# A change to a kernel

A Trainium2 kernel in raw Bass. Each change is traced through the code before it is run; then its result is given, and at the end why.

## The kernel

This version passes the check below. Parts that the changes do not touch are left out, as marked.

~~~python
import math
from contextlib import ExitStack
import concourse.bass as bass
from concourse import mybir
FP32 = mybir.dt.float32
FP32R = mybir.dt.float32r
BF16 = mybir.dt.bfloat16
INT32 = mybir.dt.int32
ALU = mybir.AluOpType
ACT = mybir.ActivationFunctionType
AX = mybir.AxisListType
def gnn_kernel(
# ... lines 13 to 25 left out
):
    N, D = x.shape
    DA = w1.shape[0]
    STEPS = u1T.shape[1]
    P = 128
    T = N // P
    BI = adjT.shape[3]
    NB = N // BI
    TB = BI // P
    JT = N // P
    UNIT = 1024
    NU = N // UNIT
    UB = TB * NU
    MU = JT // 2
# ... lines 40 to 51 left out
    LN_EPS = 1e-5
# ... lines 53 to 61 left out
    PAIRS = NB // 2
# ... lines 63 to 70 left out
    with ctx:
# ... lines 72 to 79 left out
        cut_dram = [nc.dram_tensor(f"cut_dram{s}", [N, 1], FP32, kind="Internal").ap() for s in range(STEPS)]
# ... lines 81 to 83 left out
        xn = sb("xn", [P, T, D])
# ... lines 85 to 97 left out
        oT = sb("oT", [D, BI])
        yn = sb("yn", [P, TB, D])
        t1 = sb("t1", [P, TB, D])
        t2 = sb("t2", [P, TB, D])
# ... lines 102 to 105 left out
        u_sb = sb("u_sb", [D, 2, STEPS, D])
        gain = sb("gain", [P, D])
        shift = sb("shift", [P, D])
        ident = sb("ident", [P, P])
        ones = sb("ones", [P, P])
        before = sb("before", [P, P])
# ... lines 112 to 137 left out
        norm = sb("norm", [P, T])
# ... lines 139 to 208 left out
        parts = sb("parts", [P, TB, 6])
        moments = sb("moments", [P, TB, 2])
        nmean = sb("nmean", [P, TB])
        offset = sb("offset", [P, TB])
        var = sb("var", [P, TB])
        rstd = sb("rstd", [P, TB])
        power = sb("power", [P, TB])
# ... lines 216 to 225 left out
        ZT = TB // 2
# ... lines 227 to 235 left out
        psL = [pb(f"psL{b}", [P, UNIT]) for b in range(3)]
        psO = pb("psO", [P, BI])
        psT = pb("psT", [P, TB, D])
# ... lines 239 to 249 left out
        chain_v = sem("chain_v")
# ... lines 251 to 253 left out
        stored = sem("stored")
# ... lines 255 to 279 left out
        S = [step_sems(s) for s in range(STEPS)]
# ... lines 281 to 313 left out
        def sweep_slots():
            order = []
            for i in range(NB):
                for u in range(MU):
                    order.append(("mix", i * MU + u))
                    if i % 2 == 0 and i // 2 < PAIRS - 2 and PREP_LOGITS <= u < PREP_LOGITS + NU:
                        order.append(("tile", i // 2, u - PREP_LOGITS))
            order += [("tile", PAIRS - 2, n) for n in range(NU)]
            return {use: w for w, use in enumerate(order)}
# ... lines 323 to 328 stand in the diff
            return (1, 0, 1, 0, 0)[c]
        def sorted_views(s):
            return [flat[:, 0:TB * TOPS[s]].rearrange("p (t k) -> p t k", k=TOPS[s]) for flat in (
                top_sb, rel_prob[:, 0], rel_prob[:, 1], cum_keep[:, 0], cum_keep[:, 1])]
        def features(s):
            return xn if s == 0 else xa
        def flows(s):
            return xn if s == 0 else xf
        @block.sync
        def _(sp):
# ... lines 339 to 349 left out
            for s in range(STEPS):
                g = S[s]
                def rank_store(i):
                    sp.wait_ge(g["st_cut"], i + 1)
                    rows = bass.ds(i * TB, TB)
                    over = g["cut_late"] if s > 0 and i >= EARLY else g["cut_out"]
                    with nc.allow_non_contiguous_dma(reason="cuts go out in row order"):
                        sp.dma_start(cut_dram[s][bass.ds(i * BI, BI), :].rearrange("(t p) o -> p (t o)", p=P),
                                     ncut[:, rows]).then_inc(over, 16)
                        if s > 0:
                            sp.dma_start(ref_dram.rearrange("(p t) o -> p (t o)", p=P)[:, rows],
                                         ncut[:, rows]).then_inc(over, 16)
                        for dst, src in ((norm_dram, norm), (top_dram, top_exp)):
                            sp.dma_start(dst[s].rearrange("(p t) o -> p (t o)", p=P)[:, rows],
                                         src[:, rows]).then_inc(over, 16)
# ... lines 365 to 374 left out
                def flow_load(n):
                    if n >= RING:
                        sp.wait_ge(g["adj_used"], n - RING + 1)
                    sp.dma_start(adj_in[:, n % RING], adjT[n // PARTS, :, bass.ds(n % PARTS * JQ, JQ), :]).then_inc(g["adj_in"][n % RING], 16)
# ... lines 379 to 399 left out
                def mix_loads(i, first):
                    if not first:
                        sp.wait_ge(g["cut_used"], i)
                    rows = cut_dram[s].rearrange("n o -> o n")[:, bass.ds(i * BI, BI)]
                    sp.dma_start(cutA[DA:DA + 1, :], rows).then_inc(g["cut_in"], 16)
                    sp.dma_start(cutA[DA + 1:DA + 2, :], rows).then_inc(g["cut_in"], 16)
                    sp.dma_start(cutB[DA + 1:DA + 2, :], rows).then_inc(g["cut_in"], 16)
                if s == 0:
                    sp.wait_ge(g["h_done"], 1)
                    sp.dma_start(norm[:], norm_dram[s].rearrange("(p t) o -> p (t o)", p=P)).then_inc(g["norm_in"], 16)
                    def mix_store(i):
                        sp.wait_ge(g["m_y_sb"], i + 1)
                        sp.dma_start(xa_dram[bass.ds(i * BI, BI), :].rearrange("(t p) d -> p t d", p=P),
                                     xa[:, bass.ds(i * TB, TB), :]).then_inc(g["xa_out"], 16)
                    def natural_loads(i, first):
                        for t in range(TB):
# ... lines 416 to 418 left out
                            sp.dma_start(natural[:, t % 2], adj[bass.ds((i * TB + t) * P, P), :]).then_inc(g["nat_in"][t % 2], 16)
# ... lines 420 to 430 left out
                else:
                    sp.wait_ge(g["counted"], 1)
                    sweeps = sp.value_load(count[0:1, 0:1], min_val=1, max_val=SWEEPS)
                    def pair_loads(r, i):
                        if i % 2 == 1:
                            sp.wait_ge(g["cut_used"], r * NB + i)
                        else:
                            p = i // 2
                            sp.wait_ge(g["h_out"], r * (PT * 32) + (p + 1) * 32)
                            tiles_ = slice(p * 2 * TB, (p + 1) * 2 * TB)
# ... lines 441 to 449 stand in the diff
                        for i in range(1, NB - 1):
# ... lines 451 to 458 stand in the diff
            n = 0
            def link(ins):
                nonlocal n
                n += 1
                ins.then_inc(pool_c, 1)
                pool.wait_ge(pool_c, n)
            link(nc.gpsimd.memset(fresh[:], NONE))
            pool.sem_inc(ready, 1)
# ... lines 467 to 487 left out
            pool.sem_inc(ready, 1)
            for s in range(STEPS):
# ... lines 490 to 497 left out
                def add_self(i):
                    pool.wait_ge(g["adj_in"][i % RING], adj_loads(s, i, i))
                    pool.sem_inc(met, 1)
# ... lines 501 to 504 left out
                def add_x(i, h):
                    pool.wait_ge(g["r_zo_sb"], 2 * i + h + 1)
                    pool.sem_inc(met, 1)
                    rows = slice(i * TB + h * ZT, i * TB + (h + 1) * ZT)
                    nc.gpsimd.tensor_tensor(t2[:, 0:ZT, :], t2[:, 0:ZT, :], xn[:, rows, :], ALU.add).then_inc(g["r_zx_sb"], 1)
                def gather_tile(r, c):
                    if c >= 2:
                        pool.wait_ge(g["h_out"], r * (PT * 32) + (c if c == PT + 1 else c - 1) * 32)
                    tile_list(r, c)
                    tile_fetch(r, c)
                def tile_list(r, c):
                    st = tile_slot(c)
                    pool.dma_start(gids[:, st, :], list_dram[s][bass.ds(r * (PT * P) + c * P, P), :]).then_inc(g["h_gid"], 16)
                def tile_fetch(r, c):
                    st = tile_slot(c)
                    pool.wait_ge(g["h_gid"], r * (PT * 16) + (c + 1) * 16)
                    pool.sem_inc(met, 1)
# ... lines 522 to 569 left out
                if s == 0:
                    tiles = pool.value_load(count[0:1, 0:1], min_val=1, max_val=T)
                    def gather(n):
                        pool.dma_start(gid[:], list_dram[s][bass.ds(n * P, P), :]).then_inc(g["h_gid"], 16)
                        pool.wait_ge(g["h_gid"], n * 16 + 16)
                        pool.sem_inc(met, 1)
# ... lines 576 to 586 left out
                    def kept_copies(n):
                        pool.wait_ge(g["h_x"], n * 48 + 48)
                        pool.wait_ge(g["h_mass"], n * 16 + 16)
                        pool.sem_inc(met, 1)
# ... lines 591 to 599 left out
                    with pool.Fori(0, tiles) as c:
                        pool.wait_ge(g["h_xt"], c + 1)
                        pool.wait_ge(g["h_exp"], c * NU + NU)
                        pool.sem_inc(met, 1)
# ... lines 604 to 608 left out
                        pool.sem_inc(met, 1)
# ... lines 610 to 617 left out
                    pool.sem_inc(g["h_done"], 1)
                    add_self(NB - 1)
                else:
                    sweeps = pool.value_load(count[0:1, 0:1], min_val=1, max_val=SWEEPS)
                    def tile_store(r, c):
                        st = tile_slot(c)
                        pool.wait_ge(g["h_cut"], r * PT + c + 1)
                        pool.wait_ge(g["h_norm"], r * PT + c + 1)
                        fetched = c + 2 if c < PT else c + 1
                        pool.wait_ge(g["h_ref"], r * (PT * 48) + fetched * 48)
                        pool.sem_inc(met, 1)
# ... lines 629 to 633 left out
                            in_=hnorms[:, st:st + 1], in_offset=None, bounds_check=N - 1, oob_is_err=False).then_inc(g["h_out"], 16)
                    chain = [0]
                    def chained(ins):
                        chain[0] += 1
# ... lines 638 to 656 stand in the diff
                    with pool.Fori(0, sweeps) as r:
                        pool.sem_clear(chain_p)
                        chain[0] = 0
                        for p in range(PAIRS):
                            if p < PAIRS - 2:
                                gather_tile(r, p + 2)
                            elif p == PAIRS - 1:
                                gather_tile(r, PT + 1)
                            if p > 0:
                                scaled(r, 2 * p - 1)
# ... lines 667 to 673 stand in the diff
            nc.tensor.matmul(psQ[:, 0:DA], w1_sb[:], w2T_sb[:], start=True, stop=True).then_inc(w_ps, 1)
            pe.wait_ge(w_sb, 1)
            pe.wait_ge(ready, 2)
            for s in range(STEPS):
                g = S[s]
                xs, fs = features(s), flows(s)
                def k_unit(of, u):
                    for hb in range(2):
                        last = nc.tensor.matmul(psL[k_bank(u)][:, hb * BI:(hb + 1) * BI], wk[:],
                                                xaT[:, (2 * u + hb) * BI:(2 * u + hb + 1) * BI], start=True, stop=True)
# ... lines 684 to 711 left out
                def mix_to_rows(i):
                    pe.wait_ge(g["m_o_sb"], i + 1)
# ... lines 714 to 794 left out
                def tile_rows(r, c):
                    pe.wait_ge(g["h_x"], r * (PT * 16) + (c + 1) * 16)
                    nc.tensor.transpose(psT[:, 0, :], xgs[:, tile_slot(c), :], ident[:]).then_inc(g["h_xt"], 1)
                def tile_q(r, c):
                    pe.wait_ge(g["h_xts"], r * PT + c + 1)
                    nc.tensor.matmul(psQ[:, 0:P], wq[:], xgT[:], start=True, stop=True).then_inc(g["h_q"], 1)
                def tile_logits(r, c, n, bank):
                    if n == 0:
                        pe.wait_ge(g["h_qlo"], r * PT + c + 1)
                    for hb in range(2):
                        cc = (n * 2 + hb) * BI
                        o = psL[bank][:, hb * BI:(hb + 1) * BI]
                        nc.tensor.matmul(o, hqA, kA[:, cc:cc + BI], start=True, stop=False)
                        last = nc.tensor.matmul(o, hqB[0:DA + 2, :], kB[0:DA + 2, cc:cc + BI], start=False, stop=True)
                    last.then_inc(g["slot_full"], 1)
# ... lines 810 to 820 left out
                else:
# ... lines 822 to 824 left out
                    for n in range(NU):
                        if n >= 3:
                            pe.wait_ge(g["slot_read"], n - 2)
# ... lines 828 to 838 left out
                if s == 0:
                    tiles = pe.value_load(count[0:1, 0:1], min_val=1, max_val=T)
                    def prepare_q(n):
                        pe.wait_ge(g["h_x"], n * 48 + 48)
                        nc.tensor.transpose(psT[:, 0, :], xg[:], ident[:]).then_inc(g["h_xt"], 1)
                        pe.wait_ge(g["h_xts"], n + 1)
                        nc.tensor.matmul(psQ[:, 0:P], wq[:], oT[:, 0:P], start=True, stop=True).then_inc(g["h_q"], 1)
                        pe.wait_ge(g["h_qlo"], n + 1)
# ... lines 847 to 876 left out
                    def mix_block(i, prev, more):
# ... lines 878 to 888 left out
                        for u in range(MU):
                            logits(u)
                            if u >= LAG:
                                if u == LAG and prev is not None:
                                    pe.wait_ge(g["m_o_sb"], i)
# ... lines 894 to 910 left out
                    def weigh(i, u):
# ... lines 912 to 916 left out
                        last.then_inc(g["mixed"], 1)
# ... lines 918 to 936 left out
                    mix_back(NB - 1)
                else:
                    sweeps = pe.value_load(count[0:1, 0:1], min_val=1, max_val=SWEEPS)
                    def tile_flag(r, c):
# ... lines 941 to 947 stand in the diff
                        w = SLOT["mix", i * MU + u]
                        slot_free(r, w)
                        for hb in range(2):
                            j = 2 * u + hb
                            o = psL[w % 3][:, hb * BI:(hb + 1) * BI]
                            nc.tensor.matmul(o, kA[:, j * P:(j + 1) * P], mqA(i), start=True, stop=False)
                            last = nc.tensor.matmul(o, kB[:, j * P:(j + 1) * P], mqB(i, slice(0, DA + 2)),
                                                    start=False, stop=True)
                        last.then_inc(g["slot_full"], 1)
# ... lines 957 to 963 stand in the diff
                            last = nc.tensor.matmul(psO[:], xs[:, j, :], kept_unit(n)[:, hb * BI:(hb + 1) * BI],
# ... lines 965 to 972 stand in the diff
                        p, c = i // 2, i // 2 + 2
                        ahead = i % 2 == 0 and p < PAIRS - 2
                        pe.wait_ge(g["m_q_lo"], r * NB + i + 1)
                        for u in range(MU):
                            mix_logits(r, i, u)
                            if ahead and PREP_LOGITS <= u < PREP_LOGITS + NU:
                                w = SLOT["tile", p, u - PREP_LOGITS]
                                slot_free(r, w)
                                tile_logits(r, c, u - PREP_LOGITS, w % 3)
                            if i * MU + u >= LAG1:
                                weigh_unit(r, i * MU + u - LAG1)
                            if u == 3 and i % 2 == 1 and p < PT:
                                tile_flag(r, p + 1)
                            if u == 5 and i > 0:
                                if i % 2 == 1 and p < PT:
                                    pe.wait_ge(g["h_read"], r * PT + p + 2)
                                mix_last(r, i - 1)
                            if u == PREP_ROWS and ahead:
                                if i > 0:
                                    pe.wait_ge(g["m_z_add"], r * NB + i)
# ... lines 993 to 995 left out
                            if u == 10 and i < NB - 1:
                                if i > 0:
                                    pe.wait_ge(g["m_z_add"], r * NB + i)
                                mix_q(r, i + 1)
# ... lines 1000 to 1025 stand in the diff
            nc.scalar.copy(wq[:, 0:DA], psQ[:, 0:DA])
            nc.scalar.copy(wq[:, DA:P], psQ[:, 0:DA]).then_inc(w_sb, 1)
            for s in range(STEPS):
                g = S[s]
                top, rel, prob, cum, keep = sorted_views(s)
                def k_hi(of, u):
                    act.wait_ge(of["k_ps"], u + 1)
                    nc.scalar.copy(kA[:, u * UNIT:(u + 1) * UNIT], psL[k_bank(u)][:]).then_inc(of["k_act"], 1)
                def q_hi(ps, sb_, i, first=0, last=TB):
                    act.wait_ge(ps, i + 1)
                    nc.scalar.copy(qA[:, first * P:last * P], psQ[:, first * P:last * P]).then_inc(sb_, 1)
                def rank_o_copy(i):
                    act.wait_ge(g["adj_used"], i * PARTS + PARTS)
                    nc.scalar.copy(flowT[:, i * BI:(i + 1) * BI] if s == 0 else oT[:], psO[:]).then_inc(g["r_o_sb"], 1)
                def rows_copy(i):
                    act.wait_ge(g["r_n_ps"], i + 1)
                    nc.scalar.copy(xf[:, i * TB:(i + 1) * TB, :], psT[:]).then_inc(g["r_n_sb"], 1)
                def other_copy(i, h):
# ... lines 1044 to 1046 left out
                    nc.scalar.copy(t2[:, 0:ZT, :], z_pair[:, :, 1, :]).then_inc(g["r_zo_sb"], 1)
                def mix_o_copy(i):
                    act.wait_ge(g["mixed"], i * MU + MU)
                    nc.scalar.copy(oT[:], psO[:]).then_inc(g["m_o_sb"], 1)
                def xaT_copy(i):
                    act.wait_ge(g["m_yt_ps"], i + 1)
                    nc.scalar.copy(xaT[:, cols(i)], psQ).then_inc(g["m_yt_sb"], 1)
                def add_rows(i, n):
                    t, q = n // 4, n % 4
                    if q % 2 == 0:
                        act.wait_ge(g["nat_in"][t % 2], i * (TB * 8) + 16 * (t // 2 + 1))
                        piece = natural[:, t % 2, q * NAT:(q + 1) * NAT]
                        nc.scalar.activation(piece, piece, ACT.Copy,
                                             accum_out=rowsum[:, bass.ds(i * TB + t, 1), q]).then_inc(g["sum_act"], 1)
# ... lines 1061 to 1064 left out
                def stats_half(i):
                    act.wait_ge(g["st_half"], i + 1)
                    nc.scalar.activation(top_exp[:, i * TB:(i + 1) * TB], top_rel[:], ACT.Exp)
                    nc.scalar.activation(ehalf[:], half[:], ACT.Exp, scale=-0.5).then_inc(g["st_ehalf"], 1)
                def rank_block(i, prev, more, turn):
                    for t in range(TB):
                        for u in range(NU):
# ... lines 1072 to 1076 left out
                            nc.scalar.activation(ps[:], ps[:], ACT.Exp, bias=umax[:, bass.ds(i * UB + k, 1)],
                                                 scale=1.0, accum_out=usum[:, bass.ds(i * UB + k, 1)]).then_inc(g["r_exp_done"], 1)
# ... lines 1079 to 1093 left out
                def tile_rows_copy(r, c):
                    act.wait_ge(g["h_xt"], r * PT + c + 1)
                    nc.scalar.copy(xgT[:], psT[:, 0, :]).then_inc(g["h_xts"], 1)
                def tile_q_hi(r, c):
                    act.wait_ge(g["h_q"], r * PT + c + 1)
                    nc.scalar.copy(hqA, psQ[:, 0:P]).then_inc(g["h_qhi"], 1)
                def tile_exp(r, c, n, bank, ready_at):
                    if n == 0:
                        act.wait_ge(g["h_ref"], r * (PT * 48) + (c + 1) * 48)
                    act.wait_ge(g["slot_full"], ready_at)
                    st = tile_slot(c)
                    nc.scalar.activation(rowexp[:, st, n * UNIT:(n + 1) * UNIT], psL[bank][:], ACT.Exp,
                                         bias=hrefs[:, st:st + 1], scale=1.0,
                                         accum_out=hsum[:, st, n:n + 1]).then_inc(g["slot_read"], 1)
# ... lines 1108 to 1133 left out
                if s == 0:
                    tiles = act.value_load(count[0:1, 0:1], min_val=1, max_val=T)
                    def prepare_q(n):
                        act.wait_ge(g["h_xt"], n + 1)
                        nc.scalar.copy(oT[:, 0:P], psT[:, 0, :]).then_inc(g["h_xts"], 1)
                        act.wait_ge(g["h_q"], n + 1)
                        nc.scalar.copy(qA[:, 0:P], psQ[:, 0:P]).then_inc(g["h_qhi"], 1)
                    def prepare_exp(n):
                        act.wait_ge(g["h_x"], n * 48 + 48)
                        turn = n % 2
                        for u in range(NU):
                            act.wait_ge(g["h_l"], n * NU + u + 1)
                            nc.scalar.activation(first_exp[:, u * UNIT:(u + 1) * UNIT],
                                                 psL[u % 3][:], ACT.Exp, bias=href[:], scale=1.0,
                                                 accum_out=hsum[:, bass.ds(turn, 1), u]).then_inc(g["h_exp"], 1)
# ... lines 1149 to 1152 left out
                    with act.Fori(0, tiles) as c:
# ... lines 1154 to 1157 left out
                        nc.scalar.activation(hcut[:], hlog[:], ACT.Identity, bias=href_out[:], scale=-1.0).then_inc(g["h_cut"], 1)
                        prepare_q(c + 1)
                        prepare_exp(c + 1)
                    def mix_block(i, prev, more):
                        for u in range(MU):
# ... lines 1163 to 1165 left out
                            nc.scalar.activation(eraw[:, u % 2, :], psL[buffer(u, MU)][:], ACT.Exp).then_inc(g["m_exp_done"], 1)
# ... lines 1167 to 1178 left out
                    def mix_q_hi(i):
                        act.wait_ge(g["m_q_ps"], i + 1)
                        nc.scalar.copy(mqA(i), psQ).then_inc(g["m_q_hi"], 1)
# ... lines 1182 to 1196 left out
                else:
                    sweeps = act.value_load(count[0:1, 0:1], min_val=1, max_val=SWEEPS)
                    def tile_cut(r, c):
                        st = tile_slot(c)
                        act.wait_ge(g["h_mid"], r * PT + c + 1)
                        nc.scalar.activation(hlog[:], hmid[:], ACT.Ln).then_inc(g["h_log"], 1)
                        act.wait_ge(g["h_log"], r * PT + c + 1)
                        nc.scalar.activation(hcuts[:, st:st + 1], hlog[:], ACT.Identity, bias=hrefs[:, st:st + 1],
                                             scale=-1.0).then_inc(g["h_cut"], 1)
                    def mix_exp(r, n):
                        w = SLOT["mix", n]
                        act.wait_ge(g["slot_full"], r * SW + AHEAD + w + 1)
                        if n >= 3:
                            act.wait_ge(g["masked"], r * (NB * MU) + n - 2)
                        nc.scalar.activation(raw_unit(n), psL[w % 3][:], ACT.Exp).then_inc(g["slot_read"], 1)
                    def mix_o_copy(r, i):
                        act.wait_ge(g["mixed"], r * (NB * MU) + (i + 1) * MU)
                        nc.scalar.copy(oT[:], psO[:]).then_inc(g["m_o_sb"], 1)
                    def mix_q_hi(r, i):
# ... lines 1216 to 1225 stand in the diff
                    def sweep_block(r, i):
                        p, c = i // 2, i // 2 + 2
                        ahead = i % 2 == 0 and p < PAIRS - 2
                        for u in range(MU):
                            mix_exp(r, i * MU + u)
                            if u == 10 and i > 0:
                                centre(r, i - 1, 0)
                            if u == 15 and i > 0:
                                centre(r, i - 1, 1)
                            if ahead and PREP_LOGITS <= u < PREP_LOGITS + NU:
                                w = SLOT["tile", p, u - PREP_LOGITS]
                                tile_exp(r, c, u - PREP_LOGITS, w % 3, r * SW + AHEAD + w + 1)
                            if u == LAG1 - 1 and i > 0:
                                mix_o_copy(r, i - 1)
# ... lines 1240 to 1242 left out
                                tile_q_hi(r, c)
                            if u == 4 and i % 2 == 1 and p < PT:
                                tile_cut(r, p + 1)
                            if u == 11 and i < NB - 1:
# ... lines 1247 to 1267 stand in the diff
            sorting = [0]
            stepped = [0]
            def fresh_chain():
                dve.sem_clear(chain_v)
                linked[0] = 0
            def link(ins):
                linked[0] += 1
                ins.then_inc(chain_v, 1)
                dve.wait_ge(chain_v, linked[0])
            def arrived(sem_, value):
                dve.wait_ge(sem_, value)
                dve.sem_inc(chain_v, 1)
                linked[0] += 1
# ... lines 1281 to 1338 left out
            dve.sem_inc(stored, 16)
# ... lines 1340 to 1349 left out
            for s in range(STEPS):
# ... lines 1351 to 1397 left out
                def cut_step(i, n):
                    if n == 0:
                        dve.sem_inc(g["st_rel"], 1)
# ... lines 1401 to 1501 left out
                    v.tensor_tensor(hqB[0:DA, :], psQ[0:DA, 0:P], hqA[0:DA, :].bitcast(FP32), ALU.subtract).then_inc(g["h_qlo"], 1)
# ... lines 1503 to 1586 left out
                if s == 0:
# ... lines 1588 to 1590 left out
                        v.tensor_tensor(qB[0:DA, 0:P], psQ[0:DA, 0:P], qA[0:DA, 0:P].bitcast(FP32), ALU.subtract).then_inc(g["h_qlo"], 1)
# ... lines 1592 to 1681 left out
                    def add_rows(i, n):
                        t, q = n // 4, n % 4
                        if q % 2 == 1:
                            dve.wait_ge(g["nat_in"][t % 2], i * (TB * 8) + 16 * (t // 2 + 1))
                            v.tensor_reduce(rowsum[:, bass.ds(i * TB + t, 1), q], natural[:, t % 2, q * NAT:(q + 1) * NAT],
                                            AX.X, ALU.add).then_inc(g["sum_dve"], 1)
# ... lines 1688 to 1695 left out
                    def mix_block(i, prev, more):
                        fresh_chain()
                        for u in range(MU):
                            dve.wait_ge(g["m_exp_done"], i * MU + u + 1)
                            if not (prev is None and u < 2):
                                dve.wait_ge(g["mixed"], i * MU + u - 1)
# ... lines 1702 to 1731 left out
                else:
# ... lines 1733 to 1736 left out
                    def tile_begin(r, c, exps_at):
                        st = tile_slot(c)
                        arrived(g["slot_read"], exps_at)
                        guess(st, hsum[:, st, :], htops[:, st:st + 1], hmasses[:, st:st + 1], hrefs[:, st:st + 1], gids[:, st, 0:1])
# ... lines 1741 to 1762 left out
                    def tile_threshold(c):
# ... lines 1764 to 1782 left out
                        dve.sem_inc(g["h_flag"], 1)
# ... lines 1784 to 1789 left out
                    def tile_settle(r, c):
# ... lines 1791 to 1793 left out
                        dve.sem_inc(g["h_read"], 1)
# ... lines 1795 to 1809 left out
                        dve.sem_inc(g["h_mid"], 1)
                        link(v.reciprocal(hkept[:], hkept[:]))
                        link(v.tensor_tensor(hnorms[:, st:st + 1], hmid[:], hkept[:], ALU.mult))
                        dve.sem_inc(g["h_norm"], 1)
# ... lines 1814 to 1816 left out
                    def cut_rows(r, i):
                        if i % 2 == 0:
                            dve.wait_ge(g["norm_in"], r * (PAIRS * 16) + (i // 2 + 1) * 16)
# ... lines 1820 to 1823 left out
                        dve.sem_inc(g["cut_used"], 1)
                        dve.sem_inc(g["m_q_lo"], 1)
                    def mask(r, n):
                        dve.wait_ge(g["slot_read"], r * SW + AHEAD + SLOT["mix", n] + 1)
                        if n >= 3:
                            dve.wait_ge(g["mixed"], r * (NB * MU) + n - 2)
                        v.scalar_tensor_tensor(out=kept_unit(n), in0=raw_unit(n), scalar=1.0, in1=raw_unit(n),
                                               op0=ALU.is_ge, op1=ALU.mult).then_inc(g["masked"], 1)
                    def spread(rows):
                        for t in range(TB):
                            last = v.bn_stats(parts[:, t, :], rows[:, t, :])
                        link(last)
                        for t in range(TB):
                            last = v.bn_aggr(moments[:, t, :], parts[:, t, :])
                        link(last)
# ... lines 1839 to 1856 stand in the diff
                            if n % 2 == 1:
                                narrow(tile_slot(c), n // 2)
                        if n in (4, 6):
                            part_sum(c, (n - 4) // 2, ALU.is_lt)
# ... lines 1861 to 1877 left out
                    def sweep_block(r, i):
                        p = i // 2
                        for u in range(MU):
# ... lines 1881 to 1896 left out
                            if p < PAIRS - 2:
                                if k == BEGIN_AT:
                                    tile_begin(r, p + 2, r * SW + AHEAD + SLOT["tile", p, NU - 1] + 1)
# ... lines 1900 to 1905 left out
                    tile_begin(0, 0, NU)
                    for n in range(12):
                        search_step(0, 0, n)
                        if n == 1:
                            z_rows(NB - 1, 0)
                        if n == 3:
# ... lines 1912 to 1931 stand in the diff
    import concourse.bacc as bacc
    from concourse.bass_utils import run_bass_kernel_spmd
    n, d = x.shape
    arrays = {
# ... lines 1936 to 1938 left out
        "adjT": adj.reshape(n // BI, BI, n // 128, 128).transpose(0, 3, 2, 1),
# ... lines 1940 to 1957 left out
~~~

## The check

Each version is built for the chip and then run in the instruction-level simulator with its race detector on. The run must end, and the outputs must be finite and agree with the reference within bounds. A version can fail by a data race, a semaphore race, a deadlock, NaN or inf, wrong values, a read of memory that it has not written, or a refusal by the build. The simulator fills memory that was never written with NaN and refuses most reads of bytes that still belong to an earlier tile.

## Change 1, to the kernel above

~~~diff
--- before.py
+++ after.py
@@ -323,6 +323,9 @@
         SLOT = sweep_slots()
         SW, AHEAD = len(SLOT), 2 * NU
         PT = PAIRS - 1
+        PIECES = NB + 1
+        NORMS = 2 * PIECES
+        LAST = [slice(h * ZT, (h + 1) * ZT) for h in range(2)]
         def prepared_in(p):
             return p + 2 if p < PAIRS - 2 else PT + 1
         def tile_slot(c):
@@ -441,9 +444,13 @@
                             sp.dma_start(norm[:, tiles_], norm_dram[s].rearrange("(p t) o -> p (t o)", p=P)[:, tiles_]).then_inc(g["norm_in"], 16)
                         mix_loads(i, True)
                     def result_store(r, i):
-                        sp.wait_ge(g["res_sb"], r * NB + i + 1)
+                        sp.wait_ge(g["res_sb"], r * PIECES + i + 1)
                         sp.dma_start(out[i * BI:(i + 1) * BI, :].rearrange("(t p) d -> p t d", p=P),
                                      t1[:]).then_inc(stored, 16)
+                    def last_store(r, h):
+                        sp.wait_ge(g["res_sb"], r * PIECES + NB + h)
+                        rows = bass.ds((NB - 1) * BI + h * (BI // 2), BI // 2)
+                        sp.dma_start(out[rows, :].rearrange("(t p) d -> p t d", p=P), t1[:, LAST[h], :]).then_inc(stored, 16)
                     with sp.Fori(0, sweeps) as r:
                         pair_loads(r, 0)
                         pair_loads(r, 1)
@@ -451,8 +458,9 @@
                             pair_loads(r, i + 1)
                             result_store(r, i - 1)
                         result_store(r, NB - 2)
-                        result_store(r, NB - 1)
-                        sp.wait_ge(stored, r * (16 * NB) + 16 * NB + 16)
+                        last_store(r, 0)
+                        last_store(r, 1)
+                        sp.wait_ge(stored, r * (16 * PIECES) + 16 * PIECES + 16)
                         sp.sem_inc(met, 1)
         @block.gpsimd
         def _(pool):
@@ -638,19 +646,23 @@
                         ins.then_inc(chain_p, 1)
                         pool.wait_ge(chain_p, chain[0])
                     def spread_of(r, i, ln):
-                        pool.wait_ge(g["var_sb"], r * (NB * 2) + i * 2 + ln + 1)
+                        pool.wait_ge(g["var_sb"], r * NORMS + i * 2 + ln + 1)
                         chained(nc.gpsimd.tensor_tensor(rstd[:], var[:], power[:], ALU.pow))
                         nc.gpsimd.tensor_tensor(offset[:], nmean[:], rstd[:], ALU.mult).then_inc(g["rstd_sb"], 1)
+                    def last_spread_of(r, ln, h):
+                        pool.wait_ge(g["var_sb"], r * NORMS + (NB - 1) * 2 + ln * 2 + h + 1)
+                        chained(nc.gpsimd.tensor_tensor(rstd[:, LAST[h]], var[:, LAST[h]], power[:, LAST[h]], ALU.pow))
+                        nc.gpsimd.tensor_tensor(offset[:, LAST[h]], nmean[:, LAST[h]], rstd[:, LAST[h]],
+                                                ALU.mult).then_inc(g["rstd_sb"], 1)
                     def add_rows(r, i):
-                        pool.wait_ge(g["centred"], r * NB + i + 1)
+                        pool.wait_ge(g["centred"], r * PIECES + i + 1)
                         pool.sem_inc(met, 1)
                         chained(nc.gpsimd.tensor_tensor(t1[:], t1[:], gain[:].unsqueeze(1).to_broadcast([P, TB, D]), ALU.mult))
                         chained(nc.gpsimd.tensor_tensor(t1[:], t1[:], shift[:].unsqueeze(1).to_broadcast([P, TB, D]), ALU.add))
                         nc.gpsimd.tensor_tensor(t1[:], t1[:], xn[:, i * TB:(i + 1) * TB, :], ALU.add).then_inc(g["normed"], 1)
                     def scaled(r, i):
                         spread_of(r, i, 0)
-                        if i < NB - 1:
-                            add_rows(r, i)
+                        add_rows(r, i)
                         spread_of(r, i, 1)
                     gather_tile(0, 1)
                     tile_store(0, 0)
@@ -667,7 +679,9 @@
                             if p < PT:
                                 tile_store(r, p + 1)
                             scaled(r, 2 * p)
-                        scaled(r, NB - 1)
+                        for ln in range(2):
+                            last_spread_of(r, ln, 0)
+                            last_spread_of(r, ln, 1)
         @block.tensor
         def _(pe):
             pe.wait_ge(loaded_first, 16 * LOADS_FIRST)
@@ -941,7 +955,7 @@
                         pe.wait_ge(g["h_flag"], r * PT + c + 1)
                         nc.tensor.matmul(psS[:, 0:1], ones[:], hflag[:], start=True, stop=True).then_inc(g["h_flags"], 1)
                     def slot_free(r, w):
-                        pe.wait_ge(g["slot_read"], r * SW + AHEAD + max(w - 2, 0))
+                        pe.wait_ge(g["slot_read"], r * SW + AHEAD + w - 2)
                     def mix_q(r, i):
                         nc.tensor.matmul(psQ, wq[:], xaT[:, cols(i)], start=True, stop=True).then_inc(g["m_q_ps"], 1)
                     def mix_logits(r, i, u):
@@ -957,7 +971,7 @@
                     def weigh_unit(r, n):
                         i, u = n // MU, n % MU
                         if u == 0 and i > 0:
-                            pe.wait_ge(g["m_o_sb"], r * NB + i)
+                            pe.wait_ge(g["m_o_sb"], r * PIECES + i)
                         pe.wait_ge(g["masked"], r * (NB * MU) + n + 1)
                         for hb in range(2):
                             j = 2 * u + hb
@@ -965,8 +979,13 @@
                                                     start=(j == 0), stop=(j == JT - 1))
                         last.then_inc(g["mixed"], 1)
                     def mix_last(r, i):
-                        pe.wait_ge(g["m_o_sb"], r * NB + i + 1)
+                        pe.wait_ge(g["m_o_sb"], r * PIECES + i + 1)
                         for t in range(TB):
+                            last = nc.tensor.matmul(psT[:, t, :], oT[:, t * P:(t + 1) * P], u_sb[:, 1, s, :], start=True, stop=True)
+                        last.then_inc(g["m_z_ps"], 1)
+                    def mix_last_half(r, h):
+                        pe.wait_ge(g["m_o_sb"], r * PIECES + NB + h)
+                        for t in range(h * ZT, (h + 1) * ZT):
                             last = nc.tensor.matmul(psT[:, t, :], oT[:, t * P:(t + 1) * P], u_sb[:, 1, s, :], start=True, stop=True)
                         last.then_inc(g["m_z_ps"], 1)
                     def sweep_block(r, i):
@@ -1000,26 +1019,24 @@
                     pe.wait_ge(g["r_z_sb"], 2 * NB)
                     tile_rows(0, 1)
                     tile_q(0, 1)
-                    for n in range(NU):
-                        pe.wait_ge(g["slot_read"], NU + n - 2)
-                        tile_logits(0, 1, n, (NU + n) % 3)
+                    pe.wait_ge(g["h_qlo"], 2)
                     tile_flag(0, 0)
                     with pe.Fori(0, sweeps) as r:
                         pe.wait_ge(g["h_qlo"], r * PT + 2)
                         pe.wait_ge(g["h_read"], r * PT + 1)
                         mix_q(r, 0)
+                        for n in range(NU):
+                            pe.wait_ge(g["slot_read"], r * SW + NU + max(n - 2, 0))
+                            tile_logits(r, 1, n, (n + 2) % 3)
                         for i in range(NB):
                             sweep_block(r, i)
                         for u in range(MU - LAG1, MU):
                             weigh_unit(r, (NB - 1) * MU + u)
-                        mix_last(r, NB - 1)
+                        mix_last_half(r, 0)
+                        mix_last_half(r, 1)
                         pe.wait_ge(g["m_z_add"], r * NB + NB)
                         tile_rows(r, PT + 1)
                         tile_q(r, PT + 1)
-                        for n in range(NU):
-                            w = SLOT["tile", PAIRS - 2, n]
-                            slot_free(r, w)
-                            tile_logits(r, PT + 1, n, w % 3)
         @block.scalar
         def _(act):
             act.wait_ge(w_ps, 1)
@@ -1216,10 +1233,22 @@
                         act.wait_ge(g["m_q_ps"], r * NB + i + 1)
                         nc.scalar.copy(mqA(i), psQ).then_inc(g["m_q_hi"], 1)
                     def centre(r, i, ln):
-                        act.wait_ge(g["rstd_sb"], r * (NB * 2) + i * 2 + ln + 1)
+                        act.wait_ge(g["rstd_sb"], r * NORMS + i * 2 + ln + 1)
                         if ln == 0:
-                            act.wait_ge(stored, r * (NB * 16) + i * 16 + 16)
+                            act.wait_ge(stored, r * (PIECES * 16) + i * 16 + 16)
                         for t in range(TB):
+                            last = nc.scalar.activation(t1[:, t, :], (yn if ln == 0 else t1)[:, t, :], ACT.Identity,
+                                                        bias=offset[:, t:t + 1], scale=rstd[:, t:t + 1])
+                        last.then_inc(g["centred"] if ln == 0 else g["res_sb"], 1)
+                    def last_o_copy(r, h):
+                        act.wait_ge(g["mixed"], r * (NB * MU) + NB * MU)
+                        c = slice(h * (BI // 2), (h + 1) * (BI // 2))
+                        nc.scalar.copy(oT[:, c], psO[:, c]).then_inc(g["m_o_sb"], 1)
+                    def last_centre(r, ln, h):
+                        act.wait_ge(g["rstd_sb"], r * NORMS + (NB - 1) * 2 + ln * 2 + h + 1)
+                        if ln == 0:
+                            act.wait_ge(stored, r * (PIECES * 16) + (NB - 1) * 16 + 16)
+                        for t in range(h * ZT, (h + 1) * ZT):
                             last = nc.scalar.activation(t1[:, t, :], (yn if ln == 0 else t1)[:, t, :], ACT.Identity,
                                                         bias=offset[:, t:t + 1], scale=rstd[:, t:t + 1])
                         last.then_inc(g["centred"] if ln == 0 else g["res_sb"], 1)
@@ -1247,21 +1276,21 @@
                                 mix_q_hi(r, i + 1)
                     tile_rows_copy(0, 1)
                     tile_q_hi(0, 1)
-                    for n in range(NU):
-                        tile_exp(0, 1, n, (NU + n) % 3, NU + n + 1)
                     tile_cut(0, 0)
                     with act.Fori(0, sweeps) as r:
                         mix_q_hi(r, 0)
+                        for n in range(NU):
+                            tile_exp(r, 1, n, (n + 2) % 3, r * SW + NU + n + 1)
                         for i in range(NB):
                             sweep_block(r, i)
-                        mix_o_copy(r, NB - 1)
+                        last_o_copy(r, 0)
+                        last_o_copy(r, 1)
+                        last_centre(r, 0, 0)
+                        last_centre(r, 0, 1)
                         tile_rows_copy(r, PT + 1)
                         tile_q_hi(r, PT + 1)
-                        centre(r, NB - 1, 0)
-                        for n in range(NU):
-                            w = SLOT["tile", PAIRS - 2, n]
-                            tile_exp(r, PT + 1, n, w % 3, r * SW + AHEAD + w + 1)
-                        centre(r, NB - 1, 1)
+                        last_centre(r, 1, 0)
+                        last_centre(r, 1, 1)
         @block.vector
         def _(dve):
             linked = [0]
@@ -1839,18 +1868,37 @@
                         v.tensor_scalar(nmean[:], moments[:, :, 0], -1.0, None, ALU.mult)
                         v.tensor_scalar(var[:], moments[:, :, 1], LN_EPS, None, ALU.add).then_inc(g["var_sb"], 1)
                     def z_add(r, i):
-                        arrived(g["m_z_ps"], r * NB + i + 1)
+                        arrived(g["m_z_ps"], r * PIECES + i + 1)
                         link(v.tensor_tensor(t2[:], psT[:], bc(norm[:, i * TB:(i + 1) * TB], D), ALU.mult))
                         dve.sem_inc(g["m_z_add"], 1)
                         link(v.tensor_tensor(yn[:], t2[:], z[:, i * TB:(i + 1) * TB, :], ALU.add))
                     def normed_spread(r, i):
                         arrived(g["normed"], r * (NB - 1) + i + 1)
                         spread(t1)
-                    def last_rows(r):
-                        arrived(g["centred"], r * NB + NB)
-                        link(v.tensor_tensor(t1[:], t1[:], gain[:].unsqueeze(1).to_broadcast([P, TB, D]), ALU.mult))
-                        link(v.tensor_tensor(t1[:], t1[:], shift[:].unsqueeze(1).to_broadcast([P, TB, D]), ALU.add))
-                        link(v.tensor_tensor(t1[:], t1[:], xn[:, (NB - 1) * TB:NB * TB, :], ALU.add))
+                    def last_spread(rows, h):
+                        for t in range(h * ZT, (h + 1) * ZT):
+                            last = v.bn_stats(parts[:, t, :], rows[:, t, :])
+                        link(last)
+                        for t in range(h * ZT, (h + 1) * ZT):
+                            last = v.bn_aggr(moments[:, t, :], parts[:, t, :])
+                        link(last)
+                        v.tensor_scalar(nmean[:, LAST[h]], moments[:, LAST[h], 0], -1.0, None, ALU.mult)
+                        v.tensor_scalar(var[:, LAST[h]], moments[:, LAST[h], 1], LN_EPS, None, ALU.add).then_inc(g["var_sb"], 1)
+                    def last_z(r, h):
+                        rows = slice((NB - 1) * TB + h * ZT, (NB - 1) * TB + (h + 1) * ZT)
+                        arrived(g["m_z_ps"], r * PIECES + NB + h)
+                        link(v.tensor_tensor(t2[:, LAST[h], :], psT[:, LAST[h], :],
+                                             norm[:, rows].unsqueeze(2).to_broadcast([P, ZT, D]), ALU.mult))
+                        if h == 1:
+                            dve.sem_inc(g["m_z_add"], 1)
+                        link(v.tensor_tensor(yn[:, LAST[h], :], t2[:, LAST[h], :], z[:, rows, :], ALU.add))
+                    def last_rows(r, h):
+                        rows = slice((NB - 1) * TB + h * ZT, (NB - 1) * TB + (h + 1) * ZT)
+                        half_ = t1[:, LAST[h], :]
+                        arrived(g["centred"], r * PIECES + NB + h)
+                        link(v.tensor_tensor(half_, half_, gain[:].unsqueeze(1).to_broadcast([P, ZT, D]), ALU.mult))
+                        link(v.tensor_tensor(half_, half_, shift[:].unsqueeze(1).to_broadcast([P, ZT, D]), ALU.add))
+                        link(v.tensor_tensor(half_, half_, xn[:, rows, :], ALU.add))
                     def search_step(r, c, n):
                         if n < 4:
                             part_sum(c, n % 2, ALU.is_lt)
@@ -1912,20 +1960,21 @@
                             z_rows(NB - 1, 1)
                         if n == 8:
                             tile_q_lo(0, 1)
-                    tile_begin(0, 1, 2 * NU)
                     sweeps = dve.value_load(count[0:1, 0:1], min_val=1, max_val=SWEEPS)
                     with dve.Fori(0, sweeps) as r:
                         fresh_chain()
                         mix_q_lo(r, 0)
                         cut_rows(r, 0)
+                        tile_begin(r, 1, r * SW + 2 * NU)
                         for i in range(NB):
                             sweep_block(r, i)
-                        z_add(r, NB - 1)
-                        spread(yn)
+                        for h in range(2):
+                            last_z(r, h)
+                            last_spread(yn, h)
+                        for h in range(2):
+                            last_rows(r, h)
+                            last_spread(t1, h)
                         tile_q_lo(r, PT + 1)
-                        last_rows(r)
-                        spread(t1)
-                        tile_begin(r, PT + 1, r * SW + AHEAD + SLOT["tile", PAIRS - 2, NU - 1] + 1)
 BI = 512
 def kernel(x, adj, L0_gnn_W1, L0_gnn_W2, L0_gnn_W3, L0_gnn_U1, L0_gnn_U2, L0_gnn_ln_g, L0_gnn_ln_b):
     import numpy as np
~~~

### Trace

1. The diff in order.
   - Constants: `PIECES = NB + 1`, `NORMS = 2 * PIECES`, `LAST` (two halves of the TB axis).
   - SP: `res_sb` and `stored` are counted in PIECES; the last block is stored as two halves of `t1`.
   - Pool: `var_sb`, `rstd_sb` and `centred` get new strides; `last_spread_of` works on halves of `rstd`, `var`, `nmean`, `offset`; `add_rows` is unconditional.
   - PE: `slot_free` loses its `max`; `m_o_sb` gets a new stride; `mix_last_half` writes halves of `psT`; tile 1's logits move from the end of a sweep to its start, with banks `(n + 2) % 3`.
   - ACT: `last_o_copy` fills halves of `oT` from `psO`; `last_centre` works on halves of `t1`; the `tile_exp` calls move likewise.
   - DVE: `last_z`, `last_spread`, `last_rows` work on halves; `tile_begin(r, 1, ...)` moves to the sweep's start.

2. Per-sweep counts. `res_sb`: NB-1 from `centre(...,1)` plus 2 from `last_centre` make PIECES. `last_store(r, 0)` waits for `r*PIECES + NB`, met by the first half; h=1 waits for NB+1. `centred` has the same total, and `last_rows` waits for NB+h. `m_o_sb`: NB-1 plus 2. `m_z_ps`: NB-1 plus 2, and `last_z` waits for NB+h. `var_sb` and `rstd_sb`: 2(NB-1) + 4 = 2NB+2 = NORMS; the wait `(NB-1)*2 + ln*2 + h + 1` gives 2NB-1, 2NB, 2NB+1, 2NB+2. `m_z_add` rises once in `last_z` for h=1, so NB stands. `normed` gets NB-1, since `scaled` now stops at i = 2(PAIRS-1) = NB-2. `stored` starts at 16 and gains 16*PIECES per sweep, as the closing wait says. All agree.

3. Do the moved logits keep the psL ring sound? The slot list holds NB*MU mix units, PAIRS-2 looped tiles and one last tile, which is now executed at the next sweep's start. At the start of sweep r, `slot_read` is `r*SW + NU`. The new wait for n=0,1,2 is that value, so every earlier unit has been read; for n=3 it is NU+1, meaning n=0 is read.
   With four units, as a 4096-node shape gives, the banks are 2, 0, 1, 2. Mix unit w=0 uses bank 0, last used by n=1; `AHEAD + 0 - 2` = 6 reads, of which NU=4 are tile 0 and two are n=0 and n=1. Bank 0 is therefore free. w=1 takes bank 1 and needs 7, so n=2 is read. Later w follow. The value of N is not printed, but the residue `n - NU` equals `n + 2` modulo 3 for NU=4.

4. Can the moved tile deadlock? PE issues `mix_q(r,0)`, then logits; ACT copies `mix_q_hi(r,0)`, then runs `tile_exp`, whose `h_ref` wait is on a gather issued before the loop or in the earlier sweep as PT+1. DVE runs `mix_q_lo`, `cut_rows`, then waits for `r*SW + 2*NU`, precisely the end of those exps. No engine waits on a later instruction of another in the printed lines. `tile_slot(1)` and `tile_slot(PT+1)` both give 0 with PT=3, so the prepared data sits in the expected slot. `hqA`/`hqB` are overwritten only after the next `tile_q`, later on PE, whose matmuls complete in order.

5. Are the SBUF halves safe? `last_o_copy(r,1)` writes columns BI/2 onward of `oT` while PE reads the first half; the ranges are disjoint. `last_spread_of(r,1,0)` rewrites `rstd[:, LAST[0]]` only after `var_sb`, which follows `last_rows(r,0)`, which waits on ACT's `centred` for that half; ACT's read of the old scale is finished. `nmean` from block NB-2 is free because `m_z_ps` follows `last_o_copy`, issued on ACT after `centre(r, NB-2, 1)` and its `rstd_sb` wait.

6. Is `t1` safe? `last_centre(...,0,...)` waits for `stored` at `(NB-1)*16 + 16`, all earlier results. The next sweep's first `centre` waits for `(r+1)*PIECES*16 + 16`, so both half stores have landed.

7. Is `psT` safe when split? It is `pb("psT", [P, TB, D])`. With BI = 512, TB = 4; `oT` is [D, BI] and is copied from `psO` with P = 128 partitions, so D = 128. The size is 4*128*4 = 2048 bytes per partition, one bank. Half 0 is bytes 0-1023 and half 1 bytes 1024-2047 of that same bank, on all four quadrants.

8. The order around it on the last block:
   - ACT: copy half 0, `m_o_sb` reaches NB; copy half 1, NB+1.
   - PE: `mix_last_half(r,0)` writes `psT[:, 0:2]` and its last matmul increments `m_z_ps` to NB. Then `mix_last_half(r,1)` waits only for `m_o_sb >= r*PIECES + NB + 1` and writes `psT[:, 2:4]`.
   - DVE: `last_z(r,0)` waits for `m_z_ps` at NB and reads `psT[:, LAST[0], :]` in a `tensor_tensor`.

   Does anything hold PE's second half until DVE's first read ends? The only DVE signal is `m_z_add`, raised for h == 1 only and awaited after both halves. ACT's second copy waits on `mixed` alone. So nothing does.

9. What that costs: the Trainium skill's PSUM page says two engines on one bank and quadrant at once raise a collision even on disjoint columns, and colliding reads mostly return wrong data. The separate columns therefore do not close the question. The old code wrote all four rows in one `mix_last` before one increment, and DVE read after it.
   Timing does not order it either: by the skill's ScalarE cost the second ACT copy of 256 columns is a few hundred nanoseconds, comparable to PE's first pair of matmuls, so the second pair can start as DVE's read runs. A clearing `start=True` in half 1 touches bits, not half 0's data, so without the collision the values would be right.

10. Other uses of the changed semaphores in omitted lines cannot be checked. The counts, ring, halves and stores close. The unordered pair in step 8, DVE read of `psT` half 0 against PE write of half 1 in the same bank, exists in every sweep, from the first. The forecast is a PSUM bank conflict reported as a data race.

Verdict before the run: it fails with a data race (chance of passing: 17 in 100).

### Result

The version failed with a data race.

~~~text
PsumBankConflict: PSUM bank conflict (core 0): DVE READ(psT) and the earlier PE WRITE(psT) both use PSUM bank 7, partitions 0-31, and nothing orders them: the earlier instruction is PE instruction #3490 and engine DVE is only synchronized with PE instructions through #3488.
Prior Instruction I-6236 :  PE Matmult out=[dt.float32@psT_set+384:[[512, 128], [1, 128]]] in=[dt.float32@u_sb_set+384:[[512, 128], [1, 128]], dt.float32@oT_set+384:[[512, 128], [1, 128]]] start_tensor_calc=True stop_tensor_calc=True tile_size=(128, 128) tile_position=(0, 0)  update:S[m_z_ps1]++1
Current Instruction I-17135 : DVE TensorTensor out=[dt.float32@t2_set:[[512, 128], [1, 256]]] in=[dt.float32@psT_set:[[512, 128], [1, 256]], dt.float32@norm_set+28:[[32, 128], [1, 2], [0, 128]]] op=AluOpType.mult  update:S[chain_v]++1
~~~

## Trying a fix

Step 8 found this pair. PE #3490 is the last matmul of `mix_last_half(r, 1)`. DVE's `last_z(r, 0)` waits only for `m_z_ps` at NB, which is #3488. Half 0's read must also wait for half 1's increment, NB + 1.

~~~diff
--- before.py
+++ after.py
@@ -1887,5 +1887,5 @@
                     def last_z(r, h):
                         rows = slice((NB - 1) * TB + h * ZT, (NB - 1) * TB + (h + 1) * ZT)
-                        arrived(g["m_z_ps"], r * PIECES + NB + h)
+                        arrived(g["m_z_ps"], r * PIECES + NB + 1)
                         link(v.tensor_tensor(t2[:, LAST[h], :], psT[:, LAST[h], :],
                                              norm[:, rows].unsqueeze(2).to_broadcast([P, ZT, D]), ALU.mult))
~~~

Both reads now follow both writes of `psT`, and `m_z_add` still holds PE's next write until the second read ends. PE's second half waits only on ACT's `m_o_sb`, so no cycle arises, and NB + 1 increments per sweep match PIECES. The halves of `oT`, the norms, the rows and the stores remain. The remaining risk is a fault further on, such as in the moved tile or in left-out users of the renumbered semaphores. Chance of passing: 86 in 100.

The patched version passed the check.

The pass confirms that the added wait closes the reported pair, and shows no further fault in the simulator (not run on a chip). It cures the fault and gives up the overlap of DVE's first read with PE's second pair of matmuls, which the rule forbids while both halves share a bank and its quadrants. "Half 0's read must also wait" is too strong: PE could wait for that read, or half 1 could use `psO`, free once both copies are done; neither was tried.

## Why change 1 failed

The rule that decides this, in the message and on the Trainium skill's PSUM page, is that two engines need an order per bank and quadrant, even at different columns. By that page a real overlap raises a collision and mostly gives wrong reads, so on a chip the results would be at risk whenever the two accesses overlap (not run).

The trace in hindsight. The forecast was right. Steps 7, 8 and 9 decided it, and they hold on the single bank, the missing order and the rule. Step 9's timing, "comparable to PE's first pair of matmuls", is a guess, since these matmuls were not timed. Step 3 assumed "a 4096-node shape"; the message's `norm_set+28` supports it, because (NB-1) × 4 = 28 gives NB = 8 and N = 4096, hence NU = 4. The lines checked in steps 3 to 6 stand in the patched version; of step 2's counts, only the wait in `last_z` changes. Step 10 leaves omitted lines unchecked.

To carry over. When one engine's write and another engine's read of a PSUM tile are split into halves handed over separately, check whether both halves share a bank and quadrant, and whether anything orders the second half's write against the first half's read; disjoint columns do not suffice.
